# A change to a kernel

A Trainium2 kernel in raw Bass for eight cores. Each change is traced through the code before it is run; then its result is given, and at the end why.

## The inputs

From the reference program:

~~~python
kernel_name = 'mk_adj_preln_d2_adj_r2_b9fc50'
~~~

The reference program's inputs, by name, type and shape, before any split over the cores:

~~~text
x: float32 [8, 1024, 128]
adj: float32 [8, 1024, 1024]
L0_gnn_fc_w: float32 [128, 1024]
L0_gnn_fc_b: float32 [1024]
L0_gnn_q_w: float32 [128, 1]
L0_gnn_q_b: float32 [1]
L0_gnn_k_w: float32 [128, 1]
L0_gnn_k_b: float32 [1]
L0_gnn_fp_w: float32 [1024, 128]
L0_gnn_fp_b: float32 [128]
L1_gnn_w_se: float32 [3, 128]
L1_gnn_b_se: float32 [3]
L1_gnn_conv1_w: float32 [128, 128, 1]
L1_gnn_bn1_g: float32 [128]
L1_gnn_bn1_b: float32 [128]
L1_gnn_bn1_m: float32 [128]
L1_gnn_bn1_v: float32 [128]
L1_gnn_conv2_w: float32 [128, 128, 17]
L1_gnn_bn2_g: float32 [128]
L1_gnn_bn2_b: float32 [128]
L1_gnn_bn2_m: float32 [128]
L1_gnn_bn2_v: float32 [128]
L1_gnn_w_msg: float32 [128, 128]
L1_gnn_b_msg: float32 [128]
L1_gnn_w_ih: float32 [384, 256]
L1_gnn_b_ih: float32 [384]
L1_gnn_w_hh: float32 [384, 128]
L1_gnn_b_hh: float32 [384]
~~~

## The kernel

This version passes the check below. Parts that the changes do not touch are left out, as marked.

~~~python
import math
from contextlib import ExitStack
import numpy as np
import concourse.bass as bass
from concourse import mybir
F32 = mybir.dt.float32
F32R = mybir.dt.float32r
ALU = mybir.AluOpType
ACT = mybir.ActivationFunctionType
AX = mybir.AxisListType
CORES = 8
P = 128
N, D, H, S = 1024, 128, 8, 3
T = N // P
HALF = N // 2
W = D + 1
TAPS = 17
PAD = TAPS // 2
EPS = 1e-5
SLOPE = 0.01
HALF_C = math.exp(30.0)
HALF_SPAN = (1.0 - SLOPE) / 2
WARM_UP = 18
RING = 16
R_ROWS = 2
PARTS = ((0, 5), (5, T))
JOBS = [(h, 0, T) for h in range(H - 2)] + [(h, *part) for part in PARTS for h in (H - 2, H - 1)]
JOB_OF_HEAD = [[job[0] for job in JOBS].index(h) for h in range(H)]
JOBS_DONE = (len(JOBS) - 2, len(JOBS))
ROWS_PROD, ROWS_SQ_N, ROWS_SQ_M = (0, 4), (32, 2), (64, 2)
DIST_ROWS = 64 + 2 * S
FEATURES = 96
VEC = {}
_at = 0
for _name, _cols in (("ident", P), ("fcb", H), ("kq_w", 2), ("qk_b", 2), ("bn", 8), ("b_gate", 6), ("b_dist", 2),
                     ("dist_scale", 2), ("minus_lo", 2), ("fp_b", D), ("b_msg", D)):
    VEC[_name] = (_at, _at + _cols)
    _at += _cols
VEC_COLS = _at
VEC_FIRST = VEC["fp_b"][0]
KQ = 2 * H
LATE = {"w_msg": (0, D), "conv1": (D, 2 * D), "w_dist": (2 * D, 2 * D + FEATURES),
        "w_hh": (2 * D + FEATURES, 2 * D + FEATURES + 3 * D)}
LATE_COLS = 2 * D + FEATURES + 3 * D
RAW_COLS = TAPS * D + 6 * D
def build(nc, x, adj_t_in, fc_t_in, fp_in, vecs_in, late_in, raw_in, out, r_dram):
    with ExitStack() as ctx:
        def sb(name, shape, dt=F32):
            return ctx.enter_context(nc.sbuf_tensor(name, shape, dt))
        def sem(name):
            return ctx.enter_context(nc.semaphore(name))
        with nc.sbuf_tensor("ring", [P, RING, N], F32) as ring, nc.sbuf_tensor("adj_t", [P, T, N], F32) as adj_t, \
                nc.sbuf_tensor("x_in", [P, T, D], F32) as x_in, nc.sbuf_tensor("h0", [P, T, D], F32) as h0:
# ... lines 54 to 56 left out
        kern_hi_tiles = sb("kern_hi_tiles", [P, T, N], F32R)
        msg_lo = sb("msg_lo", [P, T, D], F32R)
        msg_hi = sb("msg_hi", [P, T, D], F32R)
        h0_t = sb("h0_t", [P, N])
        y = sb("y", [P, T, D])
        with nc.sbuf_tensor("values2", [P, T, W], F32) as values2, nc.sbuf_tensor("values3", [P, T, W], F32) as values3:
            pass
        dist_l, dist_r = sb("dist_l", [P, T * W], F32R)[:, 0:N], sb("dist_r", [P, T * W], F32R)[:, 0:N]
        values = [sb(f"values{i}", [P, T, W]) for i in range(2)] + [values2, values3]
        r_row = [sb(f"r_row{i}", [P, N]) for i in range(R_ROWS)]
        kq_sb = sb("kq_sb", [P, T, 2 * H])
        k_low = sb("k_low", [P, T, H])
# ... lines 69 to 77 left out
        w_kq, w_val = w_all[:, 0:KQ], w_all[:, KQ:].rearrange("p (h d) -> p h d", h=2)
# ... lines 79 to 85 left out
        vecs = sb("vecs", [P, VEC_COLS])
# ... lines 87 to 91 left out
        b_gate = sb("b_gate", [P, 3])
        with nc.sbuf_tensor("fc_t", [P, H, D], F32) as fc_t, nc.sbuf_tensor("fp", [P, H, D], F32) as fp:
            pass
        conv2_hi = sb("conv2_hi", [P, TAPS, D], F32R)
        conv2_lo = sb("conv2_lo", [P, TAPS, D], F32R)
        w_ih_hi = sb("w_ih_hi", [P, 2, 3 * D], F32R)
        w_ih_lo = sb("w_ih_lo", [P, 2, 3 * D], F32R)
        conv_hi = sb("conv_hi", [P, N + 2 * PAD], F32R)
        conv_lo = sb("conv_lo", [P, N + 2 * PAD], F32R)
        nmp_hi, nmp_lo = dist_l, dist_r
        x_conv_hi = sb("x_conv_hi", [P, N], F32R)
        x_conv_lo = sb("x_conv_lo", [P, N], F32R)
        h0_hi, h0_lo = conv_hi[:, PAD:PAD + N], conv_lo[:, PAD:PAD + N]
        w_val_hi, w_val_lo = x_conv_hi[:, 0:(H - 2) * D], x_conv_lo[:, 0:(H - 2) * D]
# ... lines 106 to 108 left out
        h1_t = layer1[:, 2, :]
# ... lines 110 to 115 left out
        conv_raw, h1_biased, x1_t = ring[:, 9, :], ring[:, 10, :], ring[:, 11, :]
        dist_raw = [ring[:, 12, :], ring[:, 13, :]]
        x_conv = ring[:, 14, :]
        r_gate, gh_half, z_gate = ring[:, 12, :], ring[:, 13, :], ring[:, 15, :]
        step, kept = ring[:, 0, :], ring[:, 1, :]
        out_t = ring[:, 2, :]
        ln = []
# ... lines 123 to 129 left out
        ln_shift = sb("ln_shift", [P, T])
        def vec(name):
            return vecs[:, VEC[name][0]:VEC[name][1]]
        ident, bn = vec("ident"), vec("bn").rearrange("p (l v) -> p l v", l=2)
        b_gate_in = vec("b_gate").rearrange("p (s g) -> p s g", s=2)
        b_dist, dist_scale, minus_lo = vec("b_dist"), vec("dist_scale"), vec("minus_lo")
        w_msg, conv1_w, w_dist, w_hh = (late[:, a:b] for a, b in (LATE["w_msg"], LATE["conv1"], LATE["w_dist"],
                                                                 LATE["w_hh"]))
        banks = ctx.enter_context(nc.psum_tensor("banks", [P, 8, HALF], F32))
        def bank_pair(i):
            return banks[:, i:i + 2, :].rearrange("p c n -> p (c n)")
        o_ps = [banks[:, 0:3, :], banks[:, 3:6, :]]
        slot_b = bank_pair(6)
        q0_ps = bank_pair(1)
        w_kq_ps, bias_ps = banks[:, 5, 3 * P:3 * P + KQ], banks[:, 4, 0:H]
        kq_cols = w_kq_ps.rearrange("p (i h) -> p h i", i=2)
        w_first_ps = banks[:, 0, 0:2 * D]
        kt_ps, km_ps = banks[0:H, 0, 2 * P:3 * P], banks[:, 0, 3 * P:3 * P + H]
        kqv_ps = banks[:, 3:6, 0:3 * (KQ + D)].rearrange("p b (k c) -> p b k c", k=3)
# ... lines 149 to 152 left out
        conv2_ps = [banks[:, 3, :], banks[:, 0, :]]
        dist_ps = [bank_pair(1), bank_pair(4)]
        x1_turn_ps, nmp_ps = bank_pair(6), bank_pair(6)
        gate_h_ps, gate_r_ps, gate_z_ps = bank_pair(1), bank_pair(4), bank_pair(6)
        gate_n_ps = [banks[:, 0, :], banks[:, 3, :]]
        def first_values(t):
            return kqv_ps[:, t // 3, t % 3, KQ:]
        def o_block(j, i):
            return o_ps[j % 2][:, i // 3, (i % 3) * W:(i % 3 + 1) * W]
# ... lines 162 to 165 left out
        late_loaded, raw_loaded = sem("late_loaded"), sem("raw_loaded")
# ... lines 167 to 169 left out
        w_product, bout_product = sem("w_product"), sem("bout_product")
        kq_product, bias_product = sem("kq_product"), sem("bias_product")
        w_val_ready, w_kq_ready = sem("w_val_ready"), sem("w_kq_ready")
# ... lines 173 to 188 left out
        h0_hi_ready, h0_split = sem("h0_hi_ready"), sem("h0_split")
        w_val_hi_ready, w_val_split = sem("w_val_hi_ready"), sem("w_val_split")
# ... lines 191 to 193 left out
        h1_turned, h1_t_ready = sem("h1_turned"), sem("h1_t_ready")
# ... lines 195 to 203 left out
        nmp_product, nmp_hi_ready, nmp_ready = sem("nmp_product"), sem("nmp_hi_ready"), sem("nmp_ready")
        conv2_product, conv2_added = sem("conv2_product"), sem("conv2_added")
        x_conv_hi_ready, x_conv_ready = sem("x_conv_hi_ready"), sem("x_conv_ready")
        gate_h_product, gate_r_product = sem("gate_h_product"), sem("gate_r_product")
        gate_z_product, gate_n_product = sem("gate_z_product"), sem("gate_n_product")
        gh_ready, r_ready, rgh_ready = sem("gh_ready"), sem("r_ready"), sem("rgh_ready")
        z_tanh_ready, kept_half_ready, kept_ready = sem("z_tanh_ready"), sem("kept_half_ready"), sem("kept_ready")
        n_added, n_ready, step_ready = sem("n_added"), sem("n_ready"), sem("step_ready")
        step_scaled, out_ready = sem("step_scaled"), sem("out_ready")
        out_stored = [sem(f"out_stored{i}") for i in range(2)]
        def block(buf, t):
            return buf[:, t * P:(t + 1) * P]
        def half(buf, i):
            return buf[:, i * HALF:(i + 1) * HALF]
        def tile_slot(j, t):
            return (T * j + t) % RING
        def token_columns(part):
            return slice(PARTS[part][0] * P, PARTS[part][1] * P)
        def pieces(part):
            a, b = PARTS[part][0] * P, PARTS[part][1] * P
            cuts = [a] + [c for c in (HALF,) if a < c < b] + [b]
            return [slice(c, d) for c, d in zip(cuts, cuts[1:])]
        LN_PARTS = (((0, 4), (4, T)), PARTS)
        LATE_TAPS = 4
        def values_done(h, t):
            if h < 2:
                return T * h + t + 1
            return T * 2 * (h // 2) + T * (t // (T // 2)) + 2 * (t % (T // 2)) + h % 2 + 1
        blk = ctx.enter_context(nc.Block())
        def load_x(eng, part):
            span = slice(*LN_PARTS[0][part])
            eng.dma_start(x_in[:, span, :], x[:, span, :]).then_inc(x_loaded[part], 16)
        @blk.sync
        def _(sp):
            load_x(sp, 0)
            sp.dma_start(vecs[:, 0:VEC_FIRST], vecs_in[:, 0:VEC_FIRST]).then_inc(vecs_loaded[0], 16)
            sp.dma_start(fc_t.rearrange("p h i -> p (h i)"), fc_t_in).then_inc(fc_loaded, 16)
            sp.dma_start(fp.rearrange("p h d -> p (h d)"), fp_in).then_inc(fp_loaded, 16)
            sp.dma_start(vecs[:, VEC_FIRST:], vecs_in[:, VEC_FIRST:]).then_inc(vecs_loaded[1], 16)
            for i in range(T // 2):
                sp.dma_start(adj_t[:, 2 * i:2 * i + 2, :], adj_t_in[:, 2 * i:2 * i + 2, :]).then_inc(adj_loaded[i], 16)
            sp.wait_ge(r_stored, 16)
            for h in range(1, H):
                if h >= R_ROWS:
                    sp.wait_ge(tile_filled, T * (JOB_OF_HEAD[h - R_ROWS] + 1))
                sp.dma_start(r_row[h % R_ROWS][:, :], r_dram[h:h + 1, :].to_broadcast([P, N]))\
                  .then_inc(r_loaded[h % R_ROWS], 16)
                if h == R_ROWS - 1:
                    sp.dma_start(raw, raw_in).then_inc(raw_loaded, 16)
                    sp.dma_start(late[:, :], late_in).then_inc(late_loaded, 16)
            for i in range(2):
                sp.wait_ge(out_ready, i + 1)
                sp.dma_start(half(out, i), half(out_t, i)).then_inc(out_stored[i], 16)
            for i in range(2):
                sp.wait_ge(out_stored[i], 16)
        @blk.gpsimd
        def _(pool):
            pool.memset(ones[:, :], 1.0).then_inc(consts_ready, 1)
            pool.memset(minus_half[:, :], -0.5).then_inc(consts_ready, 1)
            def rstd(layer, part):
                s, span = ln[layer], slice(*LN_PARTS[layer][part])
                pool.wait_ge(s["s_mv"], part + 1)
                pool.tensor_scalar(s["var"][:, span], s["mv"][:, span, 1], EPS, None, ALU.add).then_inc(s["s_var"], 1)
                pool.wait_ge(s["s_var"], part + 1)
                pool.tensor_tensor(s["rstd"][:, span], s["var"][:, span], minus_half[:, span], ALU.pow)\
                    .then_inc(s["s_rstd"], 1)
            pool.wait_ge(consts_ready, 2)
            rstd(0, 0)
            rstd(0, 1)
            pool.wait_ge(w_kq_ready, 1)
            pool.tensor_scalar(wq_rep[:, :], ones[:, :], w_kq[:, H:H + 1], None, ALU.mult).then_inc(wq_rep_ready, 1)
            pool.wait_ge(vecs_loaded[0], 16)
            pool.tensor_scalar(bn_tmp[:, :, 0], bn[:, :, 3], EPS, None, ALU.add).then_inc(bn_step, 1)
            pool.wait_ge(bn_step, 1)
            pool.tensor_tensor(bn_tmp[:, :, 1], bn_tmp[:, :, 0], minus_half[:, 0:2], ALU.pow).then_inc(bn_step, 1)
            rstd(1, 0)
            rstd(1, 1)
        @blk.tensor
        def _(pe):
            pe.wait_ge(consts_ready, 1)
            for _ in range(WARM_UP):
                pe.matmul(block(slot_b, 0), ones[:, :], ones[:, :], start=True, stop=True)
            def turn_h0(part):
                pe.wait_ge(ln[0]["s_out"], part + 1)
                pe.wait_ge(h0_act_ready, part + 1)
                for t in range(*LN_PARTS[0][part]):
                    last = pe.transpose(block(slot_b, t), h0[:, t, :], ident)
                last.then_inc(h0_turned, 1)
            def score_bias():
                pe.wait_ge(kq_sum_rep_ready, 1)
                pe.matmul(bias_ps, kq_sum_rep[:, :], vec("fcb"), start=True, stop=True).then_inc(bias_product, 1)
            def first_value_weights():
                pe.wait_ge(fp_loaded, 16)
                for h in range(2):
                    last = pe.matmul(block(w_first_ps, h), fc_t[:, h, :], fp[:, h, :], start=True, stop=True)
                last.then_inc(w_product, 1)
            def other_value_weights():
                pe.wait_ge(values_ready, 2 * T)
                for h in range(2, H):
                    last = pe.matmul(block(w_rest_ps, h - 2), fc_t[:, h, :], fp[:, h, :], start=True, stop=True)
                last.then_inc(w_product, 1)
            def scores_and_values(t):
                last = pe.matmul(kqv_ps[:, t // 3, t % 3, :], block(h0_t, t), w_all[:, 0:KQ + D], start=True, stop=True)
                if t in (5, T - 1):
                    last.then_inc(k_scored, 1)
            def head_values(h):
                for t in range(T):
                    last = pe.matmul(block(slot_b, t), block(h0_t, t), w_val[:, h, :], start=True, stop=True)
                    if t % (T // 2) == T // 2 - 1:
                        last.then_inc(z_ready, 1)
            def pair_values(k):
                pe.wait_ge(values_ready, T * (k + 2))
                pe.wait_ge(h0_split, 1)
                pe.wait_ge(w_val_split, 1)
                cols = slice(k // 2 * 2 * D, (k // 2 + 1) * 2 * D)
                for i in range(T // 2):
                    t = k % 2 * (T // 2) + i
                    slot = slot_b[:, i * 2 * D:(i + 1) * 2 * D]
                    pe.matmul(slot, block(h0_hi, t), w_val_hi[:, cols], start=True, stop=False)
                    pe.matmul(slot, block(h0_hi, t), w_val_lo[:, cols], start=False, stop=False)
                    last = pe.matmul(slot, block(h0_lo, t), w_val_hi[:, cols], start=False, stop=True)
                last.then_inc(z_ready, 1)
            def spread_q0(i):
                cols = slice(i * N // 4, (i + 1) * N // 4)
                pe.matmul(q0_ps[:, cols], wq_rep[:, :], h0_t[:, cols], start=True, stop=True).then_inc(q0_product, 1)
            pe.wait_ge(vecs_loaded[0], 16)
            pe.wait_ge(fc_loaded, 16)
            for h in range(H):
                last = pe.matmul(kq_cols[:, h, :], fc_t[:, h, :], vec("kq_w"), start=True, stop=True)
            last.then_inc(kq_product, 1)
            turn_h0(0)
            score_bias()
            first_value_weights()
            turn_h0(1)
            pe.wait_ge(w_kq_ready, 1)
            pe.wait_ge(w_val_ready, 1)
            pe.wait_ge(b_sum_ready, 1)
# ... lines 341 to 346 left out
            pe.wait_ge(k_part_ready, 1)
            pe.transpose(kt_ps, k_part[:, :], ident).then_inc(k_part_turned, 1)
            spread_q0(1)
            pe.wait_ge(k_diag_ready, 1)
            pe.matmul(km_ps, ones[0:H, :], k_diag[:, :], start=True, stop=True).then_inc(k_max_spread, 1)
            spread_q0(2)
            spread_q0(3)
            head_values(1)
            def turn_query_rows():
                pe.wait_ge(r_col_ready, 1)
                pe.wait_ge(values_ready, T)
                pe.matmul(rt_ps, r_col[:, :, :].rearrange("p h t -> p (h t)"), ident, start=True, stop=True)\
                  .then_inc(r_turned, 1)
            def output_bias():
                pe.wait_ge(fp_acc_ready, H)
                pe.wait_ge(vecs_loaded[1], 16)
                pe.wait_ge(values_ready, T * 5)
                pe.matmul(bout_ps, ones[:, :], fp_acc[:, :], start=True, stop=False)
                pe.matmul(bout_ps, ident, vec("fp_b"), start=False, stop=True).then_inc(bout_product, 1)
            def turn_h1(part):
                pe.wait_ge(ln[1]["s_out"], part + 1)
                if part == 0:
                    pe.wait_ge(values_ready, T * H)
                a, b = PARTS[part]
                for t in range(a, b):
                    last = pe.transpose(block(h1_turn_ps[part], t - a), h1[:, t, :], ident)
                last.then_inc(h1_turned, 1)
# ... lines 374 to 398 left out
            def project(ps, w, part, rows, done):
                for cols in pieces(part):
                    last = pe.matmul(ps[0:rows, cols], w, h1_t[:, cols], start=True, stop=True)
                last.then_inc(done, 1)
            def messages(part):
                for t in range(*PARTS[part]):
                    last = pe.matmul(block(msg_ps, t), block(h1_t, t), w_msg, start=True, stop=True)
                last.then_inc(msg_product, 1)
# ... lines 407 to 435 left out
            def turn_x1():
                pe.wait_ge(msg_added, 2)
                for t in range(T):
                    last = pe.transpose(block(x1_turn_ps, t), x1[:, t, :], ident)
                last.then_inc(x1_turned, 1)
            def distances(m):
                if m == 0:
                    pe.wait_ge(dist_ready, 1)
                    pe.wait_ge(s_read, 2)
                elif m == 1:
                    pe.wait_ge(conv_hi_ready, 2)
                else:
                    pe.wait_ge(kern_ready, m - 1)
                for i in range(2):
                    last = pe.matmul(half(dist_ps[m % 2], i), block(dist_l, m)[0:DIST_ROWS, :],
                                     half(dist_r, i)[0:DIST_ROWS, :], start=True, stop=True)
                last.then_inc(dist_product, 1)
            def pass_messages(m):
                if m == 0:
                    pe.wait_ge(msg_split, 1)
                    pe.wait_ge(x1_t_ready, 1)
                pe.wait_ge(kern_split, m + 1)
                terms = ((msg_hi, kern_hi), (msg_lo, kern_hi), (msg_hi, kern_lo))
                for i in range(2):
                    for n, (sent, tiles) in enumerate(terms):
                        last = pe.matmul(half(nmp_ps, i), sent[:, m, :], half(tiles[m], i), start=(m == 0 and n == 0),
                                         stop=(m == T - 1 and n == len(terms) - 1), skip_group_check=True)
                if m == T - 1:
                    last.then_inc(nmp_product, 1)
            def from_in(g, i):
                hi, lo = ((x_conv_hi, x_conv_lo), (nmp_hi, nmp_lo))[i]
                w_hi, w_lo = w_ih_hi[:, i, g * D:(g + 1) * D], w_ih_lo[:, i, g * D:(g + 1) * D]
                return [(w_hi, hi), (w_hi, lo), (w_lo, hi)]
            def gate(slots, early, late_terms, done, by_halves=False):
                for first, group in ((True, early), (False, late_terms)):
                    if not first and group:
                        pe.wait_ge(nmp_ready, 2)
                    for i in range(2):
                        for n, (w, v) in enumerate(group):
                            ends = n == len(group) - 1 and (not first or not late_terms)
                            last = pe.matmul(slots[i], w, half(v, i), start=(first and n == 0), stop=ends,
                                             skip_group_check=True)
                        if group is (late_terms or early) and (by_halves or i == 1):
                            last.then_inc(done, 1)
            def hidden(g):
                return [(w_hh[:, g * D:(g + 1) * D], h1_t)]
            def halves(slot):
                return [half(slot, 0), half(slot, 1)]
            pe.wait_ge(late_loaded, 16)
            project_part(0)
            pe.wait_ge(conv_filled, 1)
# ... lines 487 to 493 left out
            for m in range(T):
                pass_messages(m)
            pe.wait_ge(kern_ready, T)
            gate(halves(gate_h_ps), hidden(2), [], gate_h_product)
            pe.wait_ge(x_conv_ready, 2)
            gate(halves(gate_r_ps), hidden(0) + from_in(0, 0), from_in(0, 1), gate_r_product, by_halves=True)
            gate(gate_n_ps, from_in(2, 0), from_in(2, 1), gate_n_product, by_halves=True)
            gate(halves(gate_z_ps), hidden(1) + from_in(1, 0), from_in(1, 1), gate_z_product, by_halves=True)
        @blk.scalar
        def _(act):
            def copy(dst, src):
                return act.activation(dst, src, ACT.Copy)
            load_x(act, 1)
# ... lines 507 to 510 left out
                                          scale=ln[0]["rstd"][:, t:t + 1])
                last.then_inc(h0_act_ready, 1)
            act.wait_ge(kq_product, 1)
            copy(w_kq, w_kq_ps).then_inc(w_kq_ready, 1)
            act.wait_ge(h0_turned, 1)
            act.activation(half(h0_t, 0), half(slot_b, 0), ACT.Relu).then_inc(h0_t_ready[0], 1)
            act.wait_ge(w_product, 1)
            copy(w_val[:, 0:2, :].rearrange("p h d -> p (h d)"), w_first_ps).then_inc(w_val_ready, 1)
            act.wait_ge(q0_ready, 1)
            act.activation(half(r_row[0], 0), half(r_row[0], 0), ACT.Exp, scale=-HALF_SPAN).then_inc(r0_half_ready, 1)
            act.wait_ge(k_low_ready, 1)
            act.activation(p_col[:, :, :], k_low[:, :, :], ACT.Exp, scale=HALF_SPAN).then_inc(p_half_ready, 1)
            act.wait_ge(q0_ready, 2)
            act.activation(half(r_row[0], 1), half(r_row[0], 1), ACT.Exp, scale=-HALF_SPAN).then_inc(r0_half_ready, 1)
            act.wait_ge(p_half_ready, 1)
            act.activation(p_col[:, :, :], p_col[:, :, :], ACT.Square, scale=HALF_C)
            act.activation(v_col[:, :, :], k_low[:, :, :], ACT.Exp, scale=SLOPE).then_inc(pv_ready, 1)
            act.wait_ge(pv_ready, 1)
            def scale_values(h):
                for t in range(T):
                    if h > 0 and t % (T // 2) == 0:
                        act.wait_ge(z_ready, 2 * (h - 1) + t // (T // 2) + 1)
                    if t == 0:
                        copy(values[h][:, :, D:W], v_col[:, :, h:h + 1])
                    act.activation(values[h][:, t, 0:D], first_values(t) if h == 0 else block(slot_b, t), ACT.Copy,
                                   scale=v_col[:, t, h:h + 1]).then_inc(values_ready, 1)
            def scale_pair(k):
                act.wait_ge(z_ready, 2 + k + 1)
                heads = (k // 2 * 2 + 2, k // 2 * 2 + 3)
                if k % 2 == 0:
                    for h in heads:
                        copy(values[h % 4][:, :, D:W], v_col[:, :, h:h + 1])
                for i in range(T // 2):
                    t = k % 2 * (T // 2) + i
                    for h in heads:
                        act.activation(values[h % 4][:, t, 0:D], slot_b[:, (2 * i + h % 2) * D:(2 * i + h % 2 + 1) * D],
                                       ACT.Copy, scale=v_col[:, t, h:h + 1]).then_inc(values_ready, 1)
            def query_rows():
                act.wait_ge(q_ready, 1)
                act.activation(r_col[:, :, :], r_col[:, :, :], ACT.Exp, scale=-HALF_SPAN).then_inc(r_half_ready, 1)
                act.wait_ge(r_half_ready, 1)
                act.activation(r_col[:, :, :], r_col[:, :, :], ACT.Square, scale=HALF_C).then_inc(r_col_ready, 1)
            def store_query_rows():
                act.wait_ge(r_turned, 1)
                copy(r_turned_sb[:, :], rt_ps).then_inc(r_turned_read, 1)
                act.wait_ge(r_turned_read, 1)
                act.dma_start(r_dram.rearrange("h (t n) -> (h t) n", t=T), r_turned_sb[:, :]).then_inc(r_stored, 16)
# ... lines 558 to 560 left out
            scale_values(1)
            copy(h0_hi, h0_t[:, :]).then_inc(h0_hi_ready, 1)
            for k in range(-1, H - 2):
                if k >= 0:
                    scale_pair(k)
                else:
                    act.wait_ge(w_product, 2)
                    copy(w_val_hi, w_rest_ps).then_inc(w_val_hi_ready, 1)
                    act.wait_ge(ln[0]["s_out"], 2)
                    act.wait_ge(h0_act_ready, 2)
                    act.activation(y[:, :, :], h0[:, :, :], ACT.Relu).then_inc(y_ready, 1)
                if k == 2:
                    act.wait_ge(bout_product, 1)
                    copy(b_out[:, :], bout_ps).then_inc(b_out_ready, 1)
                    act.wait_ge(raw_loaded, 16)
                    copy(conv2_hi[:, :, :].rearrange("p k o -> p (k o)"), taps_raw).then_inc(split_hi_ready, 1)
                elif k == 3:
                    copy(w_ih_hi[:, :, :].rearrange("p i n -> p (i n)"), ih_raw).then_inc(split_hi_ready, 1)
            def tanh_y(part):
                act.wait_ge(head_added, JOBS_DONE[part])
                span = slice(*PARTS[part])
                act.activation(y_tanh[:, span, :], y[:, span, :], ACT.Tanh, scale=0.5).then_inc(y_tanh_ready, 1)
            def copy_h1_t(part):
                act.wait_ge(h1_turned, part + 1)
                act.activation(h1_t[:, token_columns(part)], h1_turn_ps[part], ACT.Relu).then_inc(h1_t_ready, 1)
            def conv_input(part):
                cols = token_columns(part)
                act.wait_ge(conv1_product, part + 1)
                act.activation(conv_hi[:, PAD + cols.start:PAD + cols.stop], conv1_ps[:, cols], ACT.Relu,
                               bias=bn_aff[:, 0, 1:2], scale=bn_aff[:, 0, 0:1]).then_inc(conv_filled, 1)
                act.activation(conv_raw[:, cols], conv1_ps[:, cols], ACT.Relu, bias=bn_aff[:, 0, 1:2],
                               scale=bn_aff[:, 0, 0:1]).then_inc(conv_hi_ready, 1)
            def dist_features(part):
                cols = token_columns(part)
                act.wait_ge(s_product, part + 1)
                for side, (r0, r1), func in ((0, (0, 64), ACT.Identity), (0, (64, DIST_ROWS), ACT.Square),
                                             (1, (0, 32), ACT.Identity), (1, (32, 64), ACT.Square),
                                             (1, (64, DIST_ROWS), ACT.Identity)):
                    scale = dist_scale[r0:r1, side:side + 1] if func == ACT.Identity else 1.0
                    last = act.activation(dist_raw[side][r0:r1, cols], feature_ps[r0:r1, cols], func,
                                          bias=b_dist[r0:r1, side:side + 1], scale=scale)
                last.then_inc(s_read, 1)
# ... lines 603 to 618 left out
            def split_kernel_hi(m):
                act.wait_ge(masked_ready, m + 1)
                copy(kern_hi[m], kern[m]).then_inc(kern_hi_ready, 1)
            def conv_hi_part(i):
                act.wait_ge(conv2_added, i + 1)
                act.activation(half(x_conv_hi, i), half(x_conv, i), ACT.Relu).then_inc(x_conv_hi_ready, 1)
            act.wait_ge(x1_turned, 1)
            copy(x1_t[:, :], x1_turn_ps).then_inc(x1_t_ready, 1)
            for m in range(T):
                act.wait_ge(dist_product, m + 1)
# ... lines 629 to 636 left out
            for i in range(2):
                copy(half(nmp_hi, i), half(nmp_ps, i)).then_inc(nmp_hi_ready, 1)
            act.wait_ge(gate_h_product, 1)
            act.activation(gh_half[:, :], gate_h_ps, ACT.Identity, bias=b_gate[:, 2:3], scale=0.5).then_inc(gh_ready, 1)
            for i in range(2):
                act.wait_ge(gate_r_product, i + 1)
# ... lines 643 to 645 left out
                act.wait_ge(n_added, i + 1)
                act.activation(half(r_gate, i), half(r_gate, i), ACT.Tanh, bias=b_gate_in[:, 0, 2:3])\
                   .then_inc(n_ready, 1)
            for i in range(2):
                act.wait_ge(gate_z_product, i + 1)
                act.activation(half(z_gate, i), half(gate_z_ps, i), ACT.Tanh, bias=b_gate[:, 1:2], scale=0.5)\
                   .then_inc(z_tanh_ready, 1)
        @blk.vector
        def _(dve):
            def moments(layer, src, part):
                s, (a, b) = ln[layer], LN_PARTS[layer][part]
                for t in range(a, b):
                    last = dve.bn_stats(s["stats"][:, t, :], src[:, t, :])
                last.then_inc(s["s_stats"], 1)
                dve.wait_ge(s["s_stats"], part + 1)
                for t in range(a, b):
                    last = dve.bn_aggr(s["mv"][:, t, :], s["stats"][:, t, :])
                last.then_inc(s["s_mv"], 1)
            def normalise(layer, src, dst, part):
                s, (a, b) = ln[layer], LN_PARTS[layer][part]
# ... lines 666 to 681 left out
            dve.tensor_scalar(kq_sum_rep[:, :], ones[:, :], vec("kq_w")[:, 0:1], vec("kq_w")[:, 1:2], ALU.mult, ALU.add)\
               .then_inc(kq_sum_rep_ready, 1)
            dve.tensor_tensor(qk_b_sum[:, :], vec("qk_b")[:, 0:1], vec("qk_b")[:, 1:2], ALU.add)\
# ... lines 685 to 717 left out
            def query_columns():
                dve.tensor_tensor(r_col[:, :, :].rearrange("p h t -> p t h"), kq_sb[:, :, H:KQ],
                                  q_shift[:, None, :].to_broadcast([P, T, H]), ALU.add).then_inc(q_shifted, 1)
                dve.wait_ge(q_shifted, 1)
                dve.tensor_scalar(r_col[:, :, :], r_col[:, :, :], 0.0, None, ALU.max).then_inc(q_ready, 1)
            def sum_output_bias():
                for h in range(H):
                    if h == 0:
                        dve.tensor_scalar(fp_acc[:, :], fp[:, 0, :], vec("fcb")[:, 0:1], None, ALU.mult)\
                           .then_inc(fp_acc_ready, 1)
                        continue
                    dve.wait_ge(fp_acc_ready, h)
                    dve.scalar_tensor_tensor(out=fp_acc[:, :], in0=fp[:, h, :], scalar=vec("fcb")[:, h:h + 1],
                                             in1=fp_acc[:, :], op0=ALU.mult, op1=ALU.add).then_inc(fp_acc_ready, 1)
            def add_output_bias():
                dve.wait_ge(b_out_ready, 1)
                dve.wait_ge(head_added, 5)
                dve.tensor_tensor(y[:, :, :], y[:, :, :], b_out[:, None, :].to_broadcast([P, T, D]), ALU.add)\
                   .then_inc(y_ready, 1)
# ... lines 737 to 792 left out
            def split_lo(n, lo, whole, hi):
                dve.wait_ge(split_hi_ready, n + 1)
                dve.tensor_tensor(lo, whole, hi.bitcast(F32), ALU.subtract).then_inc(split_ready, 1)
            def first_output(part):
                span = slice(*PARTS[part])
                dve.wait_ge(y_tanh_ready, part + 1)
                dve.scalar_tensor_tensor(out=x1[:, span, :], in0=y_tanh[:, span, :], scalar=0.5,
                                         in1=x_in[:, span, :], op0=ALU.mult, op1=ALU.add).then_inc(x1_ready, 1)
                dve.wait_ge(x1_ready, part + 1)
                moments(1, x1, part)
            def split_conv_in(part):
                cols = token_columns(part)
                padded = slice(PAD + cols.start, PAD + cols.stop)
                dve.wait_ge(conv_hi_ready, part + 1)
                dve.tensor_tensor(conv_lo[:, padded], conv_raw[:, cols], conv_hi[:, padded].bitcast(F32),
                                  ALU.subtract).then_inc(conv_lo_ready, 1)
            def messages(part):
                a, b = PARTS[part]
                dve.wait_ge(vecs_loaded[1], 16)
                dve.wait_ge(msg_product, part + 1)
                dve.tensor_tensor(msg[:, a:b, :], msg_ps[:, token_columns(part)].rearrange("p (t d) -> p t d", d=D),
                                  vec("b_msg")[:, None, :].to_broadcast([P, b - a, D]), ALU.add).then_inc(msg_added, 1)
                dve.wait_ge(msg_added, part + 1)
                dve.tensor_scalar(msg[:, a:b, :], msg[:, a:b, :], 0.0, None, ALU.max).then_inc(msg_ready, 1)
            def split_features():
                dve.wait_ge(s_hi_ready, 1)
                for i, buf in enumerate((dist_l, dist_r)):
                    last = dve.scalar_tensor_tensor(out=buf[0:DIST_ROWS, :], in0=buf[0:DIST_ROWS, :].bitcast(F32),
                                                    scalar=minus_lo[0:DIST_ROWS, i:i + 1],
                                                    in1=dist_raw[i][0:DIST_ROWS, :], op0=ALU.mult, op1=ALU.add)
                last.then_inc(dist_ready, 1)
            def mask_kernel(m):
                dve.wait_ge(kern_ready, m + 1)
                dve.tensor_tensor(kern[m], kern[m], adj_t[:, m, :], ALU.mult).then_inc(masked_ready, 1)
            def split_messages():
                dve.wait_ge(msg_hi_ready, 1)
                dve.wait_ge(x1_ready, 2)
                dve.tensor_tensor(msg_lo[:, :, :], msg, msg_hi[:, :, :].bitcast(F32), ALU.subtract).then_inc(msg_split, 1)
            def split_kernel_lo(m):
                dve.wait_ge(kern_hi_ready, m + 1)
                dve.tensor_tensor(kern_lo[m], kern[m], kern_hi[m].bitcast(F32), ALU.subtract).then_inc(kern_split, 1)
            def conv_add(i):
                dve.wait_ge(conv2_product, i + 1)
                dve.wait_ge(h1_biased_ready, 1)
                dve.scalar_tensor_tensor(out=half(x_conv, i), in0=conv2_ps[i], scalar=bn_aff[:, 1, 0:1],
                                         in1=half(h1_biased, i), op0=ALU.mult, op1=ALU.add).then_inc(conv2_added, 1)
            def conv_lo_part(i):
                dve.wait_ge(x_conv_hi_ready, i + 1)
                dve.scalar_tensor_tensor(out=half(x_conv_lo, i), in0=half(x_conv, i), scalar=0.0,
                                         in1=half(x_conv_hi, i).bitcast(F32), op0=ALU.max,
                                         op1=ALU.subtract).then_inc(x_conv_ready, 1)
# ... lines 844 to 846 left out
            dve.wait_ge(h0_hi_ready, 1)
            dve.tensor_tensor(h0_lo, h0_t[:, :], h0_hi.bitcast(F32), ALU.subtract).then_inc(h0_split, 1)
            dve.wait_ge(w_val_hi_ready, 1)
            dve.tensor_tensor(w_val_lo, w_rest_ps, w_val_hi.bitcast(F32), ALU.subtract).then_inc(w_val_split, 1)
            score_tiles(1)
            for j in range(len(JOBS)):
# ... lines 853 to 862 left out
                elif j == 2:
                    dve.tensor_scalar(x_in[:, :, :], x_in[:, :, :], 0.5, None, ALU.add).then_inc(x_half_ready, 1)
                elif j == 3:
                    split_lo(0, conv2_lo[:, :, :].rearrange("p k o -> p (k o)"), taps_raw,
                             conv2_hi[:, :, :].rearrange("p k o -> p (k o)"))
                elif j == 4:
                    add_output_bias()
                    split_lo(1, w_ih_lo[:, :, :].rearrange("p i n -> p (i n)"), ih_raw,
                             w_ih_hi[:, :, :].rearrange("p i n -> p (i n)"))
                elif j == JOBS_DONE[0] - 1:
                    dve.wait_ge(x_half_ready, 1)
                    first_output(0)
                    normalise(1, x1, h1, 0)
# ... lines 876 to 896 left out
                dve.tensor_tensor(half(nmp_lo, i), half(nmp_ps, i), half(nmp_hi, i).bitcast(F32), ALU.subtract)\
                   .then_inc(nmp_ready, 1)
            dve.wait_ge(x1_t_ready, 1)
            dve.scalar_tensor_tensor(out=kept[:, :], in0=h1_t[:, :], scalar=0.5, in1=x1_t[:, :], op0=ALU.mult,
                                     op1=ALU.add).then_inc(kept_half_ready, 1)
            dve.wait_ge(gh_ready, 1)
            for i in range(2):
                dve.wait_ge(r_ready, i + 1)
                dve.scalar_tensor_tensor(out=half(gh_half, i), in0=half(r_gate, i), scalar=1.0, in1=half(gh_half, i),
                                         op0=ALU.add, op1=ALU.mult).then_inc(rgh_ready, 1)
            for i in range(2):
                dve.wait_ge(gate_n_product, i + 1)
                dve.wait_ge(rgh_ready, i + 1)
                dve.tensor_tensor(half(r_gate, i), gate_n_ps[i], half(gh_half, i), ALU.add).then_inc(n_added, 1)
            dve.wait_ge(kept_half_ready, 1)
            for i in range(2):
                dve.wait_ge(n_ready, i + 1)
                dve.tensor_tensor(half(step, i), half(h1_t, i), half(r_gate, i), ALU.subtract).then_inc(step_ready, 1)
                dve.scalar_tensor_tensor(out=half(kept, i), in0=half(r_gate, i), scalar=0.5, in1=half(kept, i),
                                         op0=ALU.mult, op1=ALU.add).then_inc(kept_ready, 1)
            for i in range(2):
                dve.wait_ge(z_tanh_ready, i + 1)
                dve.wait_ge(step_ready, i + 1)
                dve.tensor_tensor(half(out_t, i), half(z_gate, i), half(step, i), ALU.mult).then_inc(step_scaled, 1)
                dve.wait_ge(step_scaled, i + 1)
                dve.wait_ge(kept_ready, i + 1)
                dve.scalar_tensor_tensor(out=half(out_t, i), in0=half(out_t, i), scalar=0.5, in1=half(kept, i),
                                         op0=ALU.mult, op1=ALU.add).then_inc(out_ready, 1)
def _side_by_side(columns, widths):
    joined = np.zeros((P, sum(widths)), np.float32)
    at = 0
    for a, width in zip(columns, widths):
        joined[:a.shape[0], at:at + width] = a
        at += width
    return joined
def kernel(**inputs):
# ... lines 933 to 935 left out
    def l0(name):
        return a["L0_gnn_" + name]
    def l1(name):
        return a["L1_gnn_" + name]
    def rows(v):
        return np.broadcast_to(v.reshape(1, -1), (P, v.size))
    def by_gate(v):
        return v.reshape(3, P).T
    b_dist = np.zeros((FEATURES, 2), np.float32)
# ... lines 945 to 962 left out
        ident=np.eye(P, dtype=np.float32), k_rep=np.broadcast_to(l0("k_w"), (P, P)),
        q_rep=np.broadcast_to(l0("q_w"), (P, P)), fcb=l0("fc_b").reshape(H, D).T,
        kq_w=np.concatenate([l0("k_w"), l0("q_w")], axis=1),
        qk_b=np.concatenate([rows(l0("q_b")), rows(l0("k_b"))], axis=1),
        bn=np.stack([l1(f"bn{i}_{v}") for i in (1, 2) for v in "gbmv"], axis=1),
        b_gate=np.concatenate([by_gate(l1("b_ih")), by_gate(l1("b_hh"))], axis=1),
        b_dist=b_dist, dist_scale=dist_scale, minus_lo=minus_lo, fp_b=rows(l0("fp_b")), b_msg=rows(l1("b_msg")))
    vecs = _side_by_side([vec_parts[n] for n in VEC], [hi - lo for lo, hi in VEC.values()])
# ... lines 971 to 975 left out
        fc_t=np.ascontiguousarray(l0("fc_w").reshape(D, H, D).transpose(2, 1, 0).reshape(P, H * D)),
        fp=np.ascontiguousarray(l0("fp_w").reshape(H, D, D).transpose(1, 0, 2).reshape(P, H * D)),
        vecs=vecs, late=late, raw=np.ascontiguousarray(np.concatenate([taps, w_ih], axis=1)))
# ... lines 979 to 984 left out
    args = [nc.dram_tensor(name, v.shape, F32, kind="ExternalInput").ap() for name, v in in_maps[0].items()]
    out = nc.dram_tensor("out_t", (D, N), F32, kind="ExternalOutput").ap()
    r_dram = nc.dram_tensor("r_rows", (H, N), F32, kind="Internal").ap()
# ... lines 988 to 991 left out
~~~

## The check

Each version is built for the chip and then run in the instruction-level simulator with its race detector on. The run must end, and the outputs must be finite and agree with the reference within bounds. A version can fail by a data race, a semaphore race, a deadlock, NaN or inf, wrong values, a read of memory that it has not written, or a refusal by the build. The simulator fills memory that was never written with NaN and refuses most reads of bytes that still belong to an earlier tile.

## Change 1, to the kernel above

~~~diff
--- before.py
+++ after.py
@@ -13,6 +13,7 @@
 N, D, H, S = 1024, 128, 8, 3
 T = N // P
 HALF = N // 2
+QUARTER = N // 4
 W = D + 1
 TAPS = 17
 PAD = TAPS // 2
@@ -20,7 +21,7 @@
 SLOPE = 0.01
 HALF_C = math.exp(30.0)
 HALF_SPAN = (1.0 - SLOPE) / 2
-WARM_UP = 18
+WARM_UP = (18, 4)
 RING = 16
 R_ROWS = 2
 PARTS = ((0, 5), (5, T))
@@ -32,13 +33,14 @@
 FEATURES = 96
 VEC = {}
 _at = 0
-for _name, _cols in (("ident", P), ("fcb", H), ("kq_w", 2), ("qk_b", 2), ("bn", 8), ("b_gate", 6), ("b_dist", 2),
+for _name, _cols in (("kq_w", 2), ("ident", P), ("fcb", H), ("qk_b", 2), ("bn", 8), ("b_gate", 6), ("b_dist", 2),
                      ("dist_scale", 2), ("minus_lo", 2), ("fp_b", D), ("b_msg", D)):
     VEC[_name] = (_at, _at + _cols)
     _at += _cols
 VEC_COLS = _at
 VEC_FIRST = VEC["fp_b"][0]
 KQ = 2 * H
+KQ_WIDE = P // 2
 LATE = {"w_msg": (0, D), "conv1": (D, 2 * D), "w_dist": (2 * D, 2 * D + FEATURES),
         "w_hh": (2 * D + FEATURES, 2 * D + FEATURES + 3 * D)}
 LATE_COLS = 2 * D + FEATURES + 3 * D
@@ -58,11 +60,16 @@
         msg_lo = sb("msg_lo", [P, T, D], F32R)
         msg_hi = sb("msg_hi", [P, T, D], F32R)
         h0_t = sb("h0_t", [P, N])
+        x_conv_hi = sb("x_conv_hi", [P, N], F32R)
         y = sb("y", [P, T, D])
+        with nc.sbuf_tensor("values0", [P, T, W], F32) as values0, nc.sbuf_tensor("values1", [P, T, W], F32) as values1:
+            pass
+        values = [values0, values1]
+        h1_hi, h1_lo = sb("h1_hi", [P, T * W], F32R), sb("h1_lo", [P, T * W], F32R)
         with nc.sbuf_tensor("values2", [P, T, W], F32) as values2, nc.sbuf_tensor("values3", [P, T, W], F32) as values3:
             pass
         dist_l, dist_r = sb("dist_l", [P, T * W], F32R)[:, 0:N], sb("dist_r", [P, T * W], F32R)[:, 0:N]
-        values = [sb(f"values{i}", [P, T, W]) for i in range(2)] + [values2, values3]
+        values += [values2, values3]
         r_row = [sb(f"r_row{i}", [P, N]) for i in range(R_ROWS)]
         kq_sb = sb("kq_sb", [P, T, 2 * H])
         k_low = sb("k_low", [P, T, H])
@@ -94,12 +101,13 @@
             pass
         conv2_hi = sb("conv2_hi", [P, TAPS, D], F32R)
         conv2_lo = sb("conv2_lo", [P, TAPS, D], F32R)
+        w_hh_hi = sb("w_hh_hi", [P, 3 * D], F32R)
+        w_hh_lo = sb("w_hh_lo", [P, 3 * D], F32R)
         w_ih_hi = sb("w_ih_hi", [P, 2, 3 * D], F32R)
         w_ih_lo = sb("w_ih_lo", [P, 2, 3 * D], F32R)
         conv_hi = sb("conv_hi", [P, N + 2 * PAD], F32R)
         conv_lo = sb("conv_lo", [P, N + 2 * PAD], F32R)
         nmp_hi, nmp_lo = dist_l, dist_r
-        x_conv_hi = sb("x_conv_hi", [P, N], F32R)
         x_conv_lo = sb("x_conv_lo", [P, N], F32R)
         h0_hi, h0_lo = conv_hi[:, PAD:PAD + N], conv_lo[:, PAD:PAD + N]
         w_val_hi, w_val_lo = x_conv_hi[:, 0:(H - 2) * D], x_conv_lo[:, 0:(H - 2) * D]
@@ -141,8 +149,7 @@
         o_ps = [banks[:, 0:3, :], banks[:, 3:6, :]]
         slot_b = bank_pair(6)
         q0_ps = bank_pair(1)
-        w_kq_ps, bias_ps = banks[:, 5, 3 * P:3 * P + KQ], banks[:, 4, 0:H]
-        kq_cols = w_kq_ps.rearrange("p (i h) -> p h i", i=2)
+        w_kq_ps, bias_ps = banks[:, 5, :].rearrange("p (h c) -> p h c", h=H), banks[:, 4, 0:H]
         w_first_ps = banks[:, 0, 0:2 * D]
         kt_ps, km_ps = banks[0:H, 0, 2 * P:3 * P], banks[:, 0, 3 * P:3 * P + H]
         kqv_ps = banks[:, 3:6, 0:3 * (KQ + D)].rearrange("p b (k c) -> p b k c", k=3)
@@ -153,8 +160,10 @@
         conv2_ps = [banks[:, 3, :], banks[:, 0, :]]
         dist_ps = [bank_pair(1), bank_pair(4)]
         x1_turn_ps, nmp_ps = bank_pair(6), bank_pair(6)
-        gate_h_ps, gate_r_ps, gate_z_ps = bank_pair(1), bank_pair(4), bank_pair(6)
+        gate_h_ps, gate_r_ps = bank_pair(1), bank_pair(4)
         gate_n_ps = [banks[:, 0, :], banks[:, 3, :]]
+        gate_z_pieces = [(slice(0, HALF), banks[:, 6, :]), (slice(HALF, HALF + QUARTER), banks[:, 7, 0:QUARTER]),
+                         (slice(HALF + QUARTER, N), banks[:, 1, 0:QUARTER])]
         def first_values(t):
             return kqv_ps[:, t // 3, t % 3, KQ:]
         def o_block(j, i):
@@ -204,13 +213,15 @@
         nmp_product, nmp_hi_ready, nmp_ready = sem("nmp_product"), sem("nmp_hi_ready"), sem("nmp_ready")
         conv2_product, conv2_added = sem("conv2_product"), sem("conv2_added")
         x_conv_hi_ready, x_conv_ready = sem("x_conv_hi_ready"), sem("x_conv_ready")
+        h1_hi_ready, h1_split = sem("h1_hi_ready"), sem("h1_split")
+        w_hh_hi_ready, w_hh_split = sem("w_hh_hi_ready"), sem("w_hh_split")
         gate_h_product, gate_r_product = sem("gate_h_product"), sem("gate_r_product")
         gate_z_product, gate_n_product = sem("gate_z_product"), sem("gate_n_product")
         gh_ready, r_ready, rgh_ready = sem("gh_ready"), sem("r_ready"), sem("rgh_ready")
-        z_tanh_ready, kept_half_ready, kept_ready = sem("z_tanh_ready"), sem("kept_half_ready"), sem("kept_ready")
+        z_tanh_ready, kept_ready = sem("z_tanh_ready"), sem("kept_ready")
         n_added, n_ready, step_ready = sem("n_added"), sem("n_ready"), sem("step_ready")
         step_scaled, out_ready = sem("step_scaled"), sem("out_ready")
-        out_stored = [sem(f"out_stored{i}") for i in range(2)]
+        out_stored = [sem(f"out_stored{i}") for i in range(3)]
         def block(buf, t):
             return buf[:, t * P:(t + 1) * P]
         def half(buf, i):
@@ -251,10 +262,10 @@
                 if h == R_ROWS - 1:
                     sp.dma_start(raw, raw_in).then_inc(raw_loaded, 16)
                     sp.dma_start(late[:, :], late_in).then_inc(late_loaded, 16)
-            for i in range(2):
+            for i, (cols, _) in enumerate(gate_z_pieces):
                 sp.wait_ge(out_ready, i + 1)
-                sp.dma_start(half(out, i), half(out_t, i)).then_inc(out_stored[i], 16)
-            for i in range(2):
+                sp.dma_start(out[:, cols], out_t[:, cols]).then_inc(out_stored[i], 16)
+            for i in range(len(gate_z_pieces)):
                 sp.wait_ge(out_stored[i], 16)
         @blk.gpsimd
         def _(pool):
@@ -278,10 +289,16 @@
             pool.tensor_tensor(bn_tmp[:, :, 1], bn_tmp[:, :, 0], minus_half[:, 0:2], ALU.pow).then_inc(bn_step, 1)
             rstd(1, 0)
             rstd(1, 1)
+            pool.wait_ge(h1_t_ready, 2)
+            pool.tensor_copy(h1_hi[:, 0:N], h1_t[:, :]).then_inc(h1_hi_ready, 1)
+            pool.wait_ge(h1_hi_ready, 1)
+            pool.tensor_tensor(h1_lo[:, 0:N], h1_t[:, :], h1_hi[:, 0:N].bitcast(F32), ALU.subtract).then_inc(h1_split, 1)
         @blk.tensor
         def _(pe):
             pe.wait_ge(consts_ready, 1)
-            for _ in range(WARM_UP):
+            for i in range(sum(WARM_UP)):
+                if i == WARM_UP[0]:
+                    pe.wait_ge(ln[0]["s_mv"], 2)
                 pe.matmul(block(slot_b, 0), ones[:, :], ones[:, :], start=True, stop=True)
             def turn_h0(part):
                 pe.wait_ge(ln[0]["s_out"], part + 1)
@@ -329,7 +346,7 @@
             pe.wait_ge(vecs_loaded[0], 16)
             pe.wait_ge(fc_loaded, 16)
             for h in range(H):
-                last = pe.matmul(kq_cols[:, h, :], fc_t[:, h, :], vec("kq_w"), start=True, stop=True)
+                last = pe.matmul(w_kq_ps[:, h, :], fc_t[:, h, :], vecs[:, 0:KQ_WIDE], start=True, stop=True)
             last.then_inc(kq_product, 1)
             turn_h0(0)
             score_bias()
@@ -478,7 +495,8 @@
                         if group is (late_terms or early) and (by_halves or i == 1):
                             last.then_inc(done, 1)
             def hidden(g):
-                return [(w_hh[:, g * D:(g + 1) * D], h1_t)]
+                w_hi, w_lo = w_hh_hi[:, g * D:(g + 1) * D], w_hh_lo[:, g * D:(g + 1) * D]
+                return [(w_hi, h1_hi), (w_hi, h1_lo), (w_lo, h1_hi)]
             def halves(slot):
                 return [half(slot, 0), half(slot, 1)]
             pe.wait_ge(late_loaded, 16)
@@ -494,11 +512,19 @@
             for m in range(T):
                 pass_messages(m)
             pe.wait_ge(kern_ready, T)
+            pe.wait_ge(w_hh_split, 1)
+            pe.wait_ge(h1_split, 1)
             gate(halves(gate_h_ps), hidden(2), [], gate_h_product)
             pe.wait_ge(x_conv_ready, 2)
             gate(halves(gate_r_ps), hidden(0) + from_in(0, 0), from_in(0, 1), gate_r_product, by_halves=True)
             gate(gate_n_ps, from_in(2, 0), from_in(2, 1), gate_n_product, by_halves=True)
-            gate(halves(gate_z_ps), hidden(1) + from_in(1, 0), from_in(1, 1), gate_z_product, by_halves=True)
+            for i, (cols, slot) in enumerate(gate_z_pieces):
+                if i == 2:
+                    pe.wait_ge(gh_ready, 1)
+                terms = hidden(1) + from_in(1, 0) + from_in(1, 1)
+                for n, (w, v) in enumerate(terms):
+                    last = pe.matmul(slot, w, v[:, cols], start=(n == 0), stop=(n == len(terms) - 1))
+                last.then_inc(gate_z_product, 1)
         @blk.scalar
         def _(act):
             def copy(dst, src):
@@ -511,7 +537,7 @@
                                           scale=ln[0]["rstd"][:, t:t + 1])
                 last.then_inc(h0_act_ready, 1)
             act.wait_ge(kq_product, 1)
-            copy(w_kq, w_kq_ps).then_inc(w_kq_ready, 1)
+            copy(w_kq.rearrange("p (i h) -> p h i", i=2), w_kq_ps[:, :, 0:2]).then_inc(w_kq_ready, 1)
             act.wait_ge(h0_turned, 1)
             act.activation(half(h0_t, 0), half(slot_b, 0), ACT.Relu).then_inc(h0_t_ready[0], 1)
             act.wait_ge(w_product, 1)
@@ -576,6 +602,8 @@
                     copy(conv2_hi[:, :, :].rearrange("p k o -> p (k o)"), taps_raw).then_inc(split_hi_ready, 1)
                 elif k == 3:
                     copy(w_ih_hi[:, :, :].rearrange("p i n -> p (i n)"), ih_raw).then_inc(split_hi_ready, 1)
+                    act.wait_ge(late_loaded, 16)
+                    copy(w_hh_hi[:, :], w_hh).then_inc(w_hh_hi_ready, 1)
             def tanh_y(part):
                 act.wait_ge(head_added, JOBS_DONE[part])
                 span = slice(*PARTS[part])
@@ -646,10 +674,9 @@
                 act.wait_ge(n_added, i + 1)
                 act.activation(half(r_gate, i), half(r_gate, i), ACT.Tanh, bias=b_gate_in[:, 0, 2:3])\
                    .then_inc(n_ready, 1)
-            for i in range(2):
+            for i, (cols, slot) in enumerate(gate_z_pieces):
                 act.wait_ge(gate_z_product, i + 1)
-                act.activation(half(z_gate, i), half(gate_z_ps, i), ACT.Tanh, bias=b_gate[:, 1:2], scale=0.5)\
-                   .then_inc(z_tanh_ready, 1)
+                act.activation(z_gate[:, cols], slot, ACT.Tanh, bias=b_gate[:, 1:2], scale=0.5).then_inc(z_tanh_ready, 1)
         @blk.vector
         def _(dve):
             def moments(layer, src, part):
@@ -869,6 +896,9 @@
                     add_output_bias()
                     split_lo(1, w_ih_lo[:, :, :].rearrange("p i n -> p (i n)"), ih_raw,
                              w_ih_hi[:, :, :].rearrange("p i n -> p (i n)"))
+                elif j == 5:
+                    dve.wait_ge(w_hh_hi_ready, 1)
+                    dve.tensor_tensor(w_hh_lo[:, :], w_hh, w_hh_hi[:, :].bitcast(F32), ALU.subtract).then_inc(w_hh_split, 1)
                 elif j == JOBS_DONE[0] - 1:
                     dve.wait_ge(x_half_ready, 1)
                     first_output(0)
@@ -897,8 +927,7 @@
                 dve.tensor_tensor(half(nmp_lo, i), half(nmp_ps, i), half(nmp_hi, i).bitcast(F32), ALU.subtract)\
                    .then_inc(nmp_ready, 1)
             dve.wait_ge(x1_t_ready, 1)
-            dve.scalar_tensor_tensor(out=kept[:, :], in0=h1_t[:, :], scalar=0.5, in1=x1_t[:, :], op0=ALU.mult,
-                                     op1=ALU.add).then_inc(kept_half_ready, 1)
+            dve.tensor_tensor(kept[:, :], h1_t[:, :], x1_t[:, :], ALU.add).then_inc(kept_ready, 1)
             dve.wait_ge(gh_ready, 1)
             for i in range(2):
                 dve.wait_ge(r_ready, i + 1)
@@ -908,19 +937,17 @@
                 dve.wait_ge(gate_n_product, i + 1)
                 dve.wait_ge(rgh_ready, i + 1)
                 dve.tensor_tensor(half(r_gate, i), gate_n_ps[i], half(gh_half, i), ALU.add).then_inc(n_added, 1)
-            dve.wait_ge(kept_half_ready, 1)
             for i in range(2):
                 dve.wait_ge(n_ready, i + 1)
                 dve.tensor_tensor(half(step, i), half(h1_t, i), half(r_gate, i), ALU.subtract).then_inc(step_ready, 1)
-                dve.scalar_tensor_tensor(out=half(kept, i), in0=half(r_gate, i), scalar=0.5, in1=half(kept, i),
-                                         op0=ALU.mult, op1=ALU.add).then_inc(kept_ready, 1)
-            for i in range(2):
+            dve.wait_ge(kept_ready, 1)
+            for i, (cols, _) in enumerate(gate_z_pieces):
                 dve.wait_ge(z_tanh_ready, i + 1)
-                dve.wait_ge(step_ready, i + 1)
-                dve.tensor_tensor(half(out_t, i), half(z_gate, i), half(step, i), ALU.mult).then_inc(step_scaled, 1)
+                dve.wait_ge(step_ready, 1 if i == 0 else 2)
+                dve.scalar_tensor_tensor(out=out_t[:, cols], in0=z_gate[:, cols], scalar=1.0, in1=step[:, cols],
+                                         op0=ALU.subtract, op1=ALU.mult).then_inc(step_scaled, 1)
                 dve.wait_ge(step_scaled, i + 1)
-                dve.wait_ge(kept_ready, i + 1)
-                dve.scalar_tensor_tensor(out=half(out_t, i), in0=half(out_t, i), scalar=0.5, in1=half(kept, i),
+                dve.scalar_tensor_tensor(out=out_t[:, cols], in0=out_t[:, cols], scalar=0.5, in1=kept[:, cols],
                                          op0=ALU.mult, op1=ALU.add).then_inc(out_ready, 1)
 def _side_by_side(columns, widths):
     joined = np.zeros((P, sum(widths)), np.float32)
~~~

### Trace

1. Hunks in order.
- `QUARTER`, `WARM_UP = (18, 4)`, `KQ_WIDE = 64`; `kq_w` moves to the front of `VEC`.
- SBUF: `x_conv_hi` moves up; `values0`/`values1` are released and `h1_hi`/`h1_lo` take their place; new `w_hh_hi`, `w_hh_lo`.
- PSUM: `w_kq_ps` becomes all of bank 5 as (8, 64); `gate_z_ps` becomes three pieces in banks 6, 7 and 1.
- Semaphores: `h1_hi_ready`, `h1_split`, `w_hh_hi_ready`, `w_hh_split` come in, `kept_half_ready` goes, `out_stored` grows to three.
- SP: three output DMAs. Pool: split of `h1_t`. PE: a wait in the warm-up, wider kq matmuls, three-term `hidden`, new z loop.
- ACT: reordered `w_kq` copy, `w_hh_hi` copy, three z tanh calls. DVE: `w_hh_lo` at j == 5, new `kept` and output formula.

2. `VEC` order. Does the host packing follow? `vecs = _side_by_side([vec_parts[n] for n in VEC], ...)` packs in the dict's own order, and the kernel slices by name. The total stays 422 columns, and `fp_b` still starts at 166, so `vecs_loaded[0]` covers columns 0 to 165. Columns 0:64 are `kq_w` (2) followed by 62 identity columns, all written by that DMA, on which PE waits.

3. kq matmuls. Trip h=0 writes bank 5 columns 0:64, h=4 writes 256:320, h=7 writes 448:512. Each is one start/stop matmul, so clearing the bank's written-bits loses no sum. Of each 64 columns, 0 and 1 are the k and q products. The old code put them at column `i*8+h`; the new copy sends `w_kq_ps[:, :, 0:2]` in (h, i) order to `w_kq.rearrange("p (i h) -> p h i", i=2)`, again column `i*8+h`. Both sides are [P, 8, 2].

4. Does the wider use of bank 5 meet another access? The new region overlaps `kqv_ps[:, 2, ...]`, columns 0:288 for t = 6 and 7. PE prints `pe.wait_ge(w_kq_ready, 1)` before the values part, and that increment sits on the ACT copy itself. The printed work in between goes to banks 6/7, 4 and 0. No printed access meets the ACT read in bank 5.

5. Warm-up. At i = 18 PE waits `s_mv` ≥ 2. `moments(0, ...)` raises it once per part, to exactly 2. Could DVE need PE before then? `moments` itself waits only on its own `s_stats`; the start of the DVE stream is left out. Pool runs `rstd(0, 0)` and `rstd(0, 1)` before waiting for `w_kq_ready`, and ACT issues `load_x(act, 1)` first, so the printed side of the cycle stays open. The last four matmuls write bank 6 before `turn_h0` on the same engine; nothing else is printed there that early.

6. SBUF placement. `h1_hi` is T*W*4 = 4128 bytes, exactly the size of `values0`; `h1_lo` matches `values1`. The release-and-reallocate order mirrors `values2`/`values3` with `dist_l`/`dist_r`. `x_conv_hi` is live for the whole kernel at either position and `w_val_hi` remains a view of it. Growth is 2 × 1536 = 3072 bytes; the total cannot be formed, since several allocations are left out.

7. Is `values0` or `values1` still in use when Pool writes? They hold heads 0, 4 and 1, 5. Pool waits `h1_t_ready` ≥ 2. The second increment follows `h1_turned` 2, then layer-1 `s_out` 2, then `first_output(1)`, then `tanh_y(1)`, which waits `head_added` ≥ 10, every job. Moreover, `turn_h1(1)` stands behind the attend matmuls if the left-out order agrees, and the Trainium skill states that matmuls start and complete in program order. ACT's fills of those tiles precede the matmuls that used them. The bytes are free.

8. Pool's split. `tensor_copy` reads SBUF `h1_t` (PE used it as a moving operand, so it is not PSUM) and writes `h1_hi[:, 0:N]` as F32R; no PSUM operand, so the engine's limit is respected. The subtract reads `h1_hi` after `h1_hi_ready` 1. That wait matters, because the Trainium skill says consecutive Pool instructions are no barrier between Q7 cores. `h1_lo` is written over 0:N, and PE reads only columns within 0:N, after `h1_split` 1.

9. `w_hh` split. ACT at k == 3 waits `late_loaded` 16. SP issues that DMA in the h == 1 trip, after only `r_stored`, which ACT's earlier row store supplies; hence no cycle. DVE at j == 4 already waits for `split_hi_ready` 2, which ACT gives just before `w_hh_hi`, so the j == 5 wait adds only a DMA. `JOBS_DONE[0] - 1` is 7, and j runs 0 to 9, so no later branch collides. PE waits `w_hh_split` 1 before any `hidden` use.

10. `gate` with three hidden terms. For `gate_h`, early has 3 terms and late is empty: start at n = 0, stop at n = 2, one increment at i = 1. The second pass has an empty list that is not `early`, so no extra increment. `gate_r` has 6 early and 3 late: start on the first only, stop on the ninth. Operands are F32R on both sides. The three products keep hi·hi, hi·lo and lo·hi, so accuracy is close to the former fp32 product.

11. z pieces: (0:512, bank 6), (512:768, bank 7 first 256), (768:1024, bank 1 first 256). Banks 6 and 7 held `nmp_ps`: DVE's last read gives `nmp_ready` 2, whose DVE input `nmp_hi` came from ACT's read. Does PE still wait on that? `gate_r` and `gate_n` both carry late terms and execute `pe.wait_ge(nmp_ready, 2)` before the z loop. Bank 1 held `gate_h_ps`; trip i = 2 waits `gh_ready` 1, raised by ACT's only read of it. Each piece has its own bank, so ACT's tanh of piece 0 shares none with PE's writes to pieces 1 and 2. `start` clears one bank's bits, which holds just that group. Increments are 1, 2, 3; ACT waits 1, 2, 3.

12. Tail arithmetic. With t = tanh, the old result was 0.5·t·(h1−n) + 0.5·h1 + x1 + 0.5·n. The new one is 0.5·(t−1)·(h1−n) + h1 + x1, which expands to the same.

13. Tail order on DVE. `kept` is written once after `x1_t_ready`, and `kept_ready` 1 is awaited before its reads; the removed `kept_half_ready` wait guarded the in-place update, which is gone. Piece 0 needs step half 0 (`step_ready` 1), pieces 1 and 2 need half 1 (`step_ready` 2). `step_scaled` reaches i+1 before the in-place second operation. `out_ready` 1, 2, 3 gate the three DMAs over disjoint columns that cover 0:1024, and SP waits all three stores, each on its own semaphore at 16.

14. Weighing. No certain or possible fault follows from the printed lines. The riskiest new access is Pool's write of `h1_hi`/`h1_lo` over the value tiles, closed by `pool.wait_ge(h1_t_ready, 2)`; next is the z piece in bank 1, closed by `pe.wait_ge(gh_ready, 1)`. What remains open is the left-out start of DVE and the unknown SBUF total. The forecast is a pass.

Verdict before the run: it passes the check (chance of passing: 86 in 100).

### Result

The version passed the check. It also gave the right result on a Trainium2 chip.

## Why change 1 passed

A near version failed with a data race:

~~~text
RaceCondition: Single-core race (core 0)
WRITE(x_conv_hi) without proper synchronization with prior op READ(h0_t) which is DVE instruction #48, but this WRITE is only synchronized with DVE instructions through #44.
Prior Instruction I-1588 : DVE TensorTensor wait:S[h0_hi_ready]>=1 out=[dt.float32r@conv_lo_set+8:[[1040, 128], [1, 1024]]] in=[dt.float32@h0_t_set:[[1024, 128], [1, 1024]], dt.float32@conv_hi_set+8:[[1040, 128], [1, 1024]]] op=AluOpType.subtract  update:S[h0_split]++1
[cut]
~~~

From that version to this one:

~~~diff
--- before.py
+++ after.py
@@ -60,6 +60,5 @@
         msg_lo = sb("msg_lo", [P, T, D], F32R)
         msg_hi = sb("msg_hi", [P, T, D], F32R)
-        with nc.sbuf_tensor("h0_t", [P, N], F32) as h0_t:
-            pass
+        h0_t = sb("h0_t", [P, N])
         x_conv_hi = sb("x_conv_hi", [P, N], F32R)
         y = sb("y", [P, T, D])
~~~

The easiest place to break is the shared memory around the moved `x_conv_hi`. Its columns serve early as `w_val_hi`, which ACT fills with `copy(w_val_hi, w_rest_ps)` straight after `copy(h0_hi, h0_t[:, :])`. That copy waits for `w_product` 2 only, not for `h0_split`. DVE meanwhile reads `h0_t` in `dve.tensor_tensor(h0_lo, h0_t[:, :], h0_hi.bitcast(F32), ALU.subtract)`.

The passing version holds `h0_t = sb("h0_t", [P, N])` for the whole kernel, so the two tensors have separate bytes and no order is needed.

The near version released `h0_t` just before `x_conv_hi`, of the same 4096 bytes per partition, was allocated. Its message names a write of `x_conv_hi` against that DVE subtract, #48, with the writer synchronised only through #44. The message does not print the writing instruction. Of the printed writes to those bytes only the `w_val_hi` copy fits: `conv_hi_part` waits for `conv2_added`, which DVE raises in `conv_add`, much later than #48, so that write would be synchronised past #44. The rule, that an access to reused bytes must be ordered after the earlier reader, comes from the message.

The reuse that the change does add, `h1_hi`/`h1_lo` over `values0`/`values1`, is ordered by `pool.wait_ge(h1_t_ready, 2)`, behind `head_added` 10 through `tanh_y(1)`.

The trace in hindsight. The forecast was right. Step 7 decided the reuse of the value tiles, and step 11 the z piece in bank 1. Step 6 noted that `x_conv_hi` moved and that `w_val_hi` is its view, but did not ask whether `h0_t` keeps its own bytes, the hazard the near run shows.

Step 2 is false in "422 columns", "`fp_b` still starts at 166" and "columns 0 to 165": the widths before `fp_b` sum to 160, so the total is 416 and the first DMA covers 0 to 159. Step 8 gives a reason that does not apply to its wait: both Pool instructions cover the same 128 partitions from partition 0, so each Q7 core reads only what it wrote itself, and the warning it cites concerns partitions that a different core wrote.

Steps 4, 5, 7 and 9 lean partly on left-out lines: the values part, the start of DVE, the calls that raise `s_out` and `head_added`, and the row-store call. The pass settles the SBUF total and the open start of DVE.

To carry over. When a tensor is moved next to another so that it could take its bytes, check whether the earlier one is still held, and look for early views of the later one (here `w_val_hi` of `x_conv_hi`) whose write does not wait for every reader of the earlier one.
